# A change to a kernel

A Trainium2 kernel in Tile for eight cores. Each change is traced through the code before it is run; then its result is given, and at the end why.

## The inputs

From the reference program:

~~~python
kernel_name = 'mk_sandwich_d1_jaxref_r8_614a85'
_drawn_inputs = setup_float32
def setup_float32(seed: int=0):
    np.random.seed(seed)
    _w = jnp.asarray
    def _L0_attn_setup():
        import jax, jax.numpy as jnp
        import numpy as np
        DIM = 128
        key = jax.random.key(0)
        kx, kw = jax.random.split(key)
        x = jax.random.normal(kx, (4, 256, DIM), dtype=jnp.float32)
        W_qkv = jax.random.normal(kw, (3 * DIM, DIM), dtype=jnp.float32) * DIM ** (-0.5)
        return {'x': x, 'W_qkv': W_qkv}
    _L0_attn_in = _L0_attn_setup()
    def _L0_ffn_setup():
        import jax, jax.numpy as jnp
        import numpy as np
        D_IN, D_HID = (128, 512)
        def _ternary(key, shape):
            return jax.random.randint(key, shape, -1, 2).astype(jnp.float32)
        def _tlin(x, w, s):
            return jnp.einsum('bsi,oi->bso', x, w) * s
        key = jax.random.key(0)
        ks = jax.random.split(key, 12)
        inv = lambda fan: 1.0 / np.sqrt(fan).astype(np.float32)
        return {'x': jax.random.normal(ks[0], (4, 256, D_IN), dtype=jnp.float32), 'w1_w': _ternary(ks[1], (D_HID, D_IN)), 'w1_s': jax.random.uniform(ks[2], (D_HID,), dtype=jnp.float32) * inv(D_IN), 'w2_w': _ternary(ks[3], (D_HID, D_IN)), 'w2_s': jax.random.uniform(ks[4], (D_HID,), dtype=jnp.float32) * inv(D_IN), 'h1_w': _ternary(ks[5], (D_HID, D_HID)), 'h1_s': jax.random.uniform(ks[6], (D_HID,), dtype=jnp.float32) * inv(D_HID), 'h2_w': _ternary(ks[7], (D_HID, D_HID)), 'h2_s': jax.random.uniform(ks[8], (D_HID,), dtype=jnp.float32) * inv(D_HID), 'w3_w': _ternary(ks[9], (D_IN, D_HID)), 'w3_s': jax.random.uniform(ks[10], (D_IN,), dtype=jnp.float32) * inv(D_HID)}
    _L0_ffn_in = _L0_ffn_setup()
    _d = {'L0_attn_x': _L0_attn_in['x'], 'L0_attn_W_qkv': _L0_attn_in['W_qkv'], 'L0_ffn_w1_w': _L0_ffn_in['w1_w'], 'L0_ffn_w1_s': _L0_ffn_in['w1_s'], 'L0_ffn_w2_w': _L0_ffn_in['w2_w'], 'L0_ffn_w2_s': _L0_ffn_in['w2_s'], 'L0_ffn_h1_w': _L0_ffn_in['h1_w'], 'L0_ffn_h1_s': _L0_ffn_in['h1_s'], 'L0_ffn_h2_w': _L0_ffn_in['h2_w'], 'L0_ffn_h2_s': _L0_ffn_in['h2_s'], 'L0_ffn_w3_w': _L0_ffn_in['w3_w'], 'L0_ffn_w3_s': _L0_ffn_in['w3_s']}
    _x0 = _d['L0_attn_x']
    _d['L0_attn_x'] = jax.random.normal(jax.random.fold_in(jax.random.key(0), 1), (8, 256, 128), dtype=_x0.dtype)
    del _x0
    return _d
def setup_float32(seed=0):
    import zlib
    import numpy as np
    out = dict(_drawn_inputs(seed))
    spreads = {}
    factors = {}
    for name, (base, spread) in spreads.items():
        noise = np.random.default_rng([zlib.crc32(name.encode()), seed]).standard_normal(out[name].shape)
        drawn = base * np.exp(spread * noise) if base else spread * noise
        out[name] = jnp.asarray(drawn.astype(out[name].dtype))
    for name, factor in factors.items():
        out[name] = (out[name] * factor).astype(out[name].dtype)
    return out
def setup_inputs():
    return {k: jnp.asarray(v).astype(jnp.bfloat16) for k, v in setup_float32(0).items()}
~~~

## The kernel

This version passes the check below.

~~~python
import math
from concourse import bass, mybir
from concourse.kernels.custom_comms.operand import get_peer_info
from concourse.libnrt import PhysicalAddress
F32 = mybir.dt.float32
BF16 = mybir.dt.bfloat16
I32 = mybir.dt.int32
ALU = mybir.AluOpType
ACT = mybir.ActivationFunctionType
AX = mybir.AxisListType
ENG = mybir.EngineType
EPS = 1e-5
GROUPS = [list(range(8))]
def input_shard_spec():
    return {"L0_attn_x": (("core_a", "core_b", "hbm"), None, None)}
def kernel(tc, ins, outs):
    nc = tc.nc
    with (
        tc.sbuf_pool(name="const", bufs=1) as cp,
        tc.sbuf_pool(name="wk", bufs=2) as wk,
        tc.psum_pool(name="ps", bufs=1) as ps,
    ):
        every = cp.tile([128, 8, 256], BF16, name="every")
        with tc.manual_schedule():
            fin, ffn = attention(tc, nc, ins, cp, wk, ps)
            with tc.collective(replica_groups=GROUPS, shared_outs=[every[:]], sems=2) as cc:
                ffn()
                gather(tc, nc, cc, every, fin, outs[0])
def eps_columns():
    left = 128 * EPS
    cols = []
    for i in range(3):
        step = 2.0 ** (math.floor(math.log2(left ** 0.5)) - 7)
        e = step * math.floor(left ** 0.5 / step)
        cols.append(e)
        left -= e * e
    return cols
def root_of(arm):
    for pnc in range(8):
        pa = PhysicalAddress(arm.pa.node_id, arm.pa.rid, pnc)
        if pa.to_logical() == arm.logical - arm.logical % 8:
            return pa
    raise ValueError(arm)
def gather(tc, nc, cc, every, fin, out):
    for arm in tc.SwitchCoreId([ENG.Pool, ENG.SP], n=128):
        rank = arm.logical % 8
        root = root_of(arm)
        to = get_peer_info(arm.pa, root)
        if rank:
            for t in range(2):
                cc.remote_dma(every[:, rank, 128 * t:128 * t + 128], fin[:, t], remote_sem=cc.sems[rank // 4],
                              pid=to.peer_pid, routing_id=to.peer_routing_id, dma_engine_mask=to.peer_dma_mask)
            continue
        cc.wait_entry_barrier(synchronizes=[])
        nc.gpsimd.dma_start(out=out[0].rearrange("(p t) d -> p t d", t=2), in_=fin[:])
        arrivals = [0, 0]
        for pnc in range(8):
            pa = PhysicalAddress(arm.pa.node_id, arm.pa.rid, pnc)
            if pa.to_logical() % 8:
                arrivals[pa.to_logical() % 8 // 4] += 2 * get_peer_info(pa, root).peer_dma_mask.bit_count()
        for g, rows in enumerate((slice(1, 4), slice(4, 8))):
            cc.wait_inc(cc.sems[g], arrivals[g], acquire=[every[:, rows]])
            nc.sync.dma_start(out=out[rows].rearrange("r (p t) d -> p r (t d)", t=2), in_=every[:, rows])
def attention(tc, nc, ins, cp, wk, ps):
    V = nc.vector
    A = nc.scalar
    T = nc.tensor
    G = nc.gpsimd
    S = nc.sync
    wqkv = ins["L0_attn_W_qkv"]
    def bank(i, shape, name, dtype=F32):
        return ps.tile(shape, dtype, name=name, tag=f"bank{i}")
    xt = cp.tile([128, 2, 128], BF16, name="xt")
    S.dma_start(out=xt[:], in_=ins["L0_attn_x"][0].rearrange("(p t) d -> p t d", t=2))
    wq = cp.tile([128, 3, 128], BF16, name="wq")
    A.dma_start(out=wq[:], in_=wqkv[:, :].rearrange("(j e) d -> e j d", j=3))
    w3 = cp.tile([128, 512], BF16, name="w3")
    A.preload_act_table_set("natural_log_exp_and_others")
    wT = {n: cp.tile([128, 1 if n[0] == "w" else 4, 512], BF16, name=n + "T") for n in ("h1", "w1", "w2", "h2")}
    for n in wT:
        S.dma_start_transpose(out=wT[n][:], in_=ins[f"L0_ffn_{n}_w"][:, :])
    ones = cp.tile([128, 512], BF16, name="ones")
    V.memset(ones[:, 0:128], 1.0)
    V.memset(ones[:, 128:512], 1.0)
    vaug = cp.tile([128, 2, 132], BF16, name="vaug")
    for i, e in enumerate(eps_columns()):
        V.memset(vaug[:, :, 128 + i:129 + i], e)
    V.memset(vaug[:, :, 131:132], 1.0)
    ident = cp.tile([128, 128], BF16, name="ident")
    G.affine_select(out=ident[:], in_=ones[:, 0:128], compare_op=ALU.is_equal, fill=0.0, base=0,
                    pattern=[[-1, 128]], channel_multiplier=1)
    cen = cp.tile([128, 128], BF16, name="cen")
    V.tensor_scalar(cen[:], ident[:], -1.0 / 128, None, ALU.add)
    s3 = cp.tile([128, 1], BF16, name="s3")
    sb = {n: cp.tile([128, 512], BF16, name=n + "s") for n in wT}
    for n in wT:
        G.dma_start(out=sb[n][:], in_=ins[f"L0_ffn_{n}_s"][:].rearrange("(o c) -> o c", o=1).broadcast_to([128, 512]))
    G.dma_start(out=w3[:], in_=ins["L0_ffn_w3_w"][:, :])
    G.dma_start(out=s3[:], in_=ins["L0_ffn_w3_s"][:].rearrange("(p c) -> p c", c=1))
    ws = {n: cp.tile(list(wT[n].shape), BF16, name=n + "w") for n in wT}
    def scale(eng, n, k):
        eng.tensor_tensor(ws[n][:, k], wT[n][:, k], sb[n][:], ALU.mult)
    wb = bank(7, [128, 512], "wb")
    def heat(n, cols=512, rhs=ones):
        for _ in range(n):
            T.matmul(wb[:, 0:cols], ones[:, 0:128], rhs[:, 0:cols], start=True, stop=True)
    mv1 = cp.tile([128, 2, 2], F32, name="mv1")
    l1 = wk.tile([128, 2], F32, name="l1")
    r1 = wk.tile([128, 2], F32, name="r1")
    st1 = [wk.tile([128, 6], F32, name="st1") for _ in range(2)]
    V.bn_stats(out=st1[0][:], in_=xt[:, 0])
    V.bn_stats(out=st1[1][:], in_=xt[:, 1])
    for t in range(2):
        V.bn_aggr(out=mv1[:, t], in_=st1[t][:])
    for t in range(2):
        A.activation(l1[:, t:t + 1], mv1[:, t, 1:2], ACT.Ln, bias=EPS)
    for t in range(2):
        A.activation(r1[:, t:t + 1], l1[:, t:t + 1], ACT.Exp, scale=-0.5)
    negm = wk.tile([128, 2], F32, name="negm")
    V.tensor_scalar(negm[:], mv1[:, :, 0], -1.0, None, ALU.mult)
    v1e = wk.tile([128, 2], F32, name="v1e")
    V.tensor_scalar(v1e[:], mv1[:, :, 1], 1.0 + EPS, None, ALU.add)
    heat(5)
    m_ps = bank(0, [128, 128], "m_ps")
    T.matmul(m_ps[:], wq[:, 0], wq[:, 1], start=True, stop=True)
    wv_ps = bank(6, [128, 128], "wv_ps")
    T.matmul(wv_ps[:], wq[:, 2], cen[:], start=True, stop=True)
    msb = cp.tile([128, 128], BF16, name="msb")
    A.mul(msb[:], m_ps[:], 128.0 ** -0.5)
    heat(1, 256)
    xh = wk.tile([128, 2, 128], BF16, name="xh")
    xhT = cp.tile([128, 2, 128], BF16, name="xhT")
    tT = cp.tile([128, 2, 128], BF16, name="tT")
    for t in range(2):
        V.tensor_scalar(xh[:, t], xt[:, t], mv1[:, t, 0:1], r1[:, t:t + 1], ALU.subtract, ALU.mult)
    for t in range(2):
        xhT_ps = bank(2 + t, [128, 128], f"xhT_ps{t}", BF16)
        T.transpose(xhT_ps[:], xh[:, t], ident[:])
        (V.tensor_copy if t else A.copy)(xhT[:, t], xhT_ps[:])
    heat(2, 128)
    for t in range(2):
        t_ps = bank(4 + t, [128, 128], f"t_ps{t}")
        T.matmul(t_ps[:], msb[:], xhT[:, t], start=True, stop=True)
        (V.tensor_copy if t else A.copy)(tT[:, t], t_ps[:])
    wvT = cp.tile([128, 128], BF16, name="wvT")
    A.copy(wvT[:], wv_ps[:])
    xc = cp.tile([128, 2, 128], F32, name="xc")
    for t in range(2):
        A.activation(xc[:, t], xt[:, t], ACT.Identity, bias=negm[:, t:t + 1])
    s_ps = []
    st_ps = []
    heat(1, 48, tT[:, 0])
    for h in range(2):
        s_ps.append(bank(h, [128, 2, 128], f"s_ps{h}"))
        T.matmul(s_ps[h][:], tT[:, h], xhT[:], start=True, stop=True)
    v_ps = bank(6, [128, 2, 128], "v_ps")
    for t in range(2):
        T.matmul(v_ps[:, t], xhT[:, t], wvT[:], start=True, stop=True)
    for h in range(2):
        st_ps.append(bank(2 + h, [128, 2, 128], f"st_ps{h}"))
        for m in range(2):
            T.matmul(st_ps[h][:, m], xhT[:, m], tT[:, h], start=(m == 0), stop=False)
    A.copy(vaug[:, :, 0:128], v_ps[:])
    d3 = cp.tile([128, 128], BF16, name="d3")
    w3T = cp.tile([128, 4, 128], BF16, name="w3T")
    scale(G, "h1", 1)
    scale(G, "h1", 2)
    G.tensor_scalar(d3[:], cen[:], s3[:], 1.0, ALU.mult, ALU.mult)
    scale(G, "w1", 0)
    scale(G, "w2", 0)
    mx = [wk.tile([128, 1], F32, name="mx") for _ in range(2)]
    dg = [wk.tile([128, 128], BF16, name="dg") for _ in range(2)]
    for h in range(2):
        V.reduce_max(out=mx[h][:], in_=s_ps[h][:].rearrange("p a b -> p (a b)"), axis=AX.X)
    for h in range(2):
        V.tensor_scalar(dg[h][:], ident[:], mx[h][:], -1.0, ALU.mult, ALU.mult)
    scale(V, "h1", 0)
    pT = []
    for h in range(2):
        for m in range(2):
            T.matmul(st_ps[h][:, m], ones[:, 0:128], dg[h][:], start=False, stop=(m == 1))
        pT.append(wk.tile([128, 2, 128], BF16, name="pT"))
        A.activation(pT[h][:], st_ps[h][:], ACT.Exp)
    u = []
    ua = []
    for h in range(2):
        ua.append(bank((6, 2)[h], [128, 131], f"ua{h}"))
        u.append(bank(h, [128, 132], f"u{h}"))
        for m in range(2):
            T.matmul(ua[h][:], pT[h][:, m], vaug[:, m, 0:131], start=(m == 0), stop=(m == 1))
        for m in range(2):
            T.matmul(u[h][:], pT[h][:, m], vaug[:, m], start=(m == 0), stop=(m == 1))
    mu = wk.tile([128, 2], F32, name="mu")
    l2 = wk.tile([128, 2], F32, name="l2")
    r2 = wk.tile([128, 2], F32, name="r2")
    i2 = wk.tile([128, 2], F32, name="i2")
    q2 = wk.tile([128, 2], F32, name="q2")
    cr = wk.tile([128, 2], F32, name="cr")
    b3 = wk.tile([128, 2], F32, name="b3")
    l3 = wk.tile([128, 2], F32, name="l3")
    r3 = wk.tile([128, 2], F32, name="r3")
    hs = [slice(h, h + 1) for h in range(2)]
    for h in range(2):
        sq = wk.tile([128, 131], BF16, name="sq")
        A.activation(sq[:], ua[h][:], ACT.Square, scale=128.0 ** -0.5, accum_out=mu[:, hs[h]])
    for h in range(2):
        A.activation(l2[:, hs[h]], mu[:, hs[h]], ACT.Ln)
    for h in range(2):
        A.activation(r2[:, hs[h]], l2[:, hs[h]], ACT.Exp, scale=-0.5)
    for h in range(2):
        V.tensor_scalar(q2[:, hs[h]], u[h][:, 131:132], u[h][:, 131:132], -EPS, ALU.mult, ALU.mult)
        if h:
            V.reciprocal(out=i2[:], in_=mu[:])
        uc = wk.tile([128, 128], BF16, name="uc")
        V.scalar_tensor_tensor(uc[:], u[h][:, 0:128], 2.0 / 128, xc[:, h], ALU.mult, ALU.mult, accum_out=cr[:, hs[h]])
    V.tensor_tensor(b3[:], q2[:], i2[:], ALU.mult)
    V.tensor_tensor(b3[:], b3[:], v1e[:], ALU.add)
    V.tensor_tensor(cr[:], cr[:], r2[:], ALU.mult)
    V.tensor_tensor(b3[:], b3[:], cr[:], ALU.add)
    A.activation(l3[:], b3[:], ACT.Ln)
    A.activation(r3[:], l3[:], ACT.Exp, scale=-0.5)
    A.preload_act_table_set("silu_and_others")
    x2c = cp.tile([128, 2, 128], BF16, name="x2c")
    for h in range(2):
        V.scalar_tensor_tensor(x2c[:, h], u[h][:, 0:128], r2[:, hs[h]], xc[:, h], ALU.mult, ALU.add)
    p3 = bank(5, [128, 4, 128], "p3")
    heat(5, 128, uc)
    for k in range(4):
        T.matmul(p3[:, k], w3[:, 128 * k:128 * k + 128], d3[:], start=True, stop=True)
    x2 = cp.tile([128, 2, 128], F32, name="x2")
    def residual(h):
        V.scalar_tensor_tensor(x2[:, h], u[h][:, 0:128], r2[:, hs[h]], xt[:, h], ALU.mult, ALU.add)
    nT = cp.tile([128, 2, 128], BF16, name="nT")
    n = []
    n_ps = [bank(3, [128, 128], "n_ps0", BF16), bank(4, [128, 128], "n_ps1", BF16)]
    for t in range(2):
        xn = wk.tile([128, 128], BF16, name="xn")
        V.tensor_scalar(xn[:], x2c[:, t], r3[:, t:t + 1], None, ALU.mult)
        T.transpose(n_ps[t][:], xn[:], ident[:])
    heat(2, 128)
    for t in range(2):
        V.tensor_copy(nT[:, t], n_ps[t][:])
    fin = cp.tile([128, 2, 128], BF16, name="fin")
    def ffn():
        for k in range(2):
            scale(G, "h2", k)
        scale(V, "h1", 3)
        def up(w, h, b, lo, hi, name):
            t = bank(b, [128, hi - lo, 128], f"{name}_{h}{lo}")
            for c in range(lo, hi):
                T.matmul(t[:, c - lo], ws[w][:, 0, 128 * c:128 * c + 128], nT[:, h], start=True, stop=True)
            return {c: t[:, c - lo:hi - lo] for c in range(lo, hi)}
        a1 = [up("w1", 0, 6, 0, 4, "a1")]
        a2 = [up("w2", 0, 7, 0, 2, "a2")]
        a1.append(up("w1", 1, 3, 0, 4, "a1"))
        a2[0].update(up("w2", 0, 2, 2, 4, "a2"))
        a2.append(up("w2", 1, 4, 0, 4, "a2"))
        residual(0)
        residual(1)
        act = []
        for h in range(2):
            hh = wk.tile([128, 4, 128], BF16, name="hh")
            sg = wk.tile([128, 4, 128], BF16, name="sg")
            for lo, hi in ((0, 2), (2, 4)) if h == 0 else ((0, 4),):
                A.activation(sg[:, lo:hi], a1[h][lo][:, 0:hi - lo], ACT.Silu)
            for lo in (0, 2):
                V.tensor_tensor(hh[:, lo:lo + 2], a2[h][lo][:, 0:2], sg[:, lo:lo + 2], ALU.mult)
            act.append(hh)
        for k in range(2, 4):
            scale(V, "h2", k)
        A.preload_act_table_set("gelu_and_others")
        def hidden(w, rhs, name, banks, k_outer):
            where = {}
            for i, lo, hi in banks:
                t = bank(i, [128, hi - lo, 128], f"{name}{lo}")
                for c in range(lo, hi):
                    where[c] = (t, c - lo, c == lo, c == hi - 1)
            order = [(k, c) for k in range(4) for c in range(4)] if k_outer else [(k, c) for c in range(4) for k in range(4)]
            for k, c in order:
                t, j, first, last = where[c]
                T.matmul(t[:, j], w[:, k, 128 * c:128 * c + 128], rhs[:, k], start=(k == 0 and (first or not k_outer)),
                         stop=(k == 3 and (last or not k_outer)))
            return [(where[lo][0][:], lo, hi) for _, lo, hi in banks]
        def gelu(pieces, name):
            g = wk.tile([128, 4, 128], BF16, name=name)
            for piece, lo, hi in pieces:
                A.activation(g[:, lo:hi], piece, ACT.Gelu)
            return g
        def outp(g, y):
            for k in range(4):
                T.matmul(y[:], g[:, k], w3T[:, k], start=(k == 0), stop=(k == 3))
        g1 = []
        g2 = []
        p = hidden(ws["h1"], act[0], "b1_0", ((0, 0, 2), (1, 2, 4)), True)
        g1.append(gelu(p, "g1_0"))
        p = hidden(ws["h1"], act[1], "b1_1", ((6, 0, 2), (3, 2, 4)), True)
        g1.append(gelu(p, "g1_1"))
        V.tensor_copy(w3T[:], p3[:])
        p = hidden(ws["h2"], g1[0], "b2_0", ((7, 0, 4),), True)
        g2.append(gelu(p, "g2_0"))
        y = [bank(3, [128, 128], "y0"), bank(5, [128, 128], "y1")]
        p = hidden(ws["h2"], g1[1], "b2_1", ((4, 0, 2), (0, 2, 3), (1, 3, 4)), False)
        g2.append(gelu(p, "g2_1"))
        outp(g2[0], y[0])
        A.preload_act_table_set("natural_log_exp_and_others")
        outp(g2[1], y[1])
        ys = []
        mv4 = wk.tile([128, 2, 2], F32, name="mv4")
        for h in range(2):
            st4 = wk.tile([128, 6], F32, name="st4")
            ysb = wk.tile([128, 128], F32, name="ysb")
            V.bn_stats(out=st4[:], in_=y[h][:])
            if h:
                V.tensor_copy(ys[0][:], y[0][:])
            V.bn_aggr(out=mv4[:, h], in_=st4[:])
            ys.append(ysb)
        V.tensor_copy(ys[1][:], y[1][:])
        l4 = wk.tile([128, 2], F32, name="l4")
        r4 = wk.tile([128, 2], F32, name="r4")
        A.activation(l4[:], mv4[:, :, 1], ACT.Ln, bias=EPS)
        A.activation(r4[:], l4[:], ACT.Exp, scale=-0.5)
        for h in range(2):
            V.scalar_tensor_tensor(fin[:, h], ys[h][:], r4[:, h:h + 1], x2[:, h], ALU.mult, ALU.add)
    return fin, ffn
~~~

## The check

Each version is built for the chip and then run in the instruction-level simulator with its race detector on. The run must end, and the outputs must be finite and agree with the reference within bounds. A version can fail by a data race, a semaphore race, a deadlock, NaN or inf, wrong values, a read of memory that it has not written, or a refusal by the build. The simulator fills memory that was never written with NaN and refuses most reads of bytes that still belong to an earlier tile. Tile gives a tile its slot at its first write; tiles of one tag take their slots in the order in which the code first writes them, while other ready work may be reordered; a deadlock over slots is found when the kernel is built.

## Change 1, to the kernel above

~~~diff
--- before.py
+++ after.py
@@ -302,23 +302,14 @@
         p = hidden(ws["h2"], g1[1], "b2_1", ((4, 0, 2), (0, 2, 3), (1, 3, 4)), False)
         g2.append(gelu(p, "g2_1"))
         outp(g2[0], y[0])
-        A.preload_act_table_set("natural_log_exp_and_others")
         outp(g2[1], y[1])
-        ys = []
         mv4 = wk.tile([128, 2, 2], F32, name="mv4")
+        r4 = wk.tile([128, 2], F32, name="r4")
         for h in range(2):
             st4 = wk.tile([128, 6], F32, name="st4")
-            ysb = wk.tile([128, 128], F32, name="ysb")
             V.bn_stats(out=st4[:], in_=y[h][:])
-            if h:
-                V.tensor_copy(ys[0][:], y[0][:])
             V.bn_aggr(out=mv4[:, h], in_=st4[:])
-            ys.append(ysb)
-        V.tensor_copy(ys[1][:], y[1][:])
-        l4 = wk.tile([128, 2], F32, name="l4")
-        r4 = wk.tile([128, 2], F32, name="r4")
-        A.activation(l4[:], mv4[:, :, 1], ACT.Ln, bias=EPS)
-        A.activation(r4[:], l4[:], ACT.Exp, scale=-0.5)
+            G.tensor_scalar(r4[:, h:h + 1], mv4[:, h, 1:2], EPS, -0.5, ALU.add, ALU.pow)
         for h in range(2):
-            V.scalar_tensor_tensor(fin[:, h], ys[h][:], r4[:, h:h + 1], x2[:, h], ALU.mult, ALU.add)
+            V.scalar_tensor_tensor(fin[:, h], y[h][:], r4[:, h:h + 1], x2[:, h], ALU.mult, ALU.add)
     return fin, ffn
~~~

### Trace

1. The diff, in order.
- `A.preload_act_table_set("natural_log_exp_and_others")` between the two `outp` calls goes; no buffer is touched.
- `ys`, the two `ysb` tiles (tag `ysb`, pool `wk`, 2 slots) and the copies out of `y[0]` (bank3) and `y[1]` (bank5) go.
- `r4` ([128, 2] F32, pool `wk`) moves above the loop; `l4` goes with its Ln and Exp activations.
- New per h: `G.tensor_scalar(r4[:, h:h + 1], mv4[:, h, 1:2], EPS, -0.5, ALU.add, ALU.pow)` on GpSimd.
- The final `V.scalar_tensor_tensor` reads `y[h][:]` in PSUM in place of `ys[h][:]` in SBUF.

2. The new GpSimd operation: is each operand in a memory that GpSimd reaches? `mv4` comes from `wk.tile([128, 2, 2], F32, name="mv4")` and `r4` from `wk.tile([128, 2], F32, name="r4")`. `wk` is `tc.sbuf_pool`, so both are SBUF. The Trainium skill's GPSIMD page says this engine has no PSUM access; none is asked for. Shapes: the output `r4[:, 0:1]` is [128, 1], the input `mv4[:, 0, 1:2]` is [128, 1]; for h=1 columns 1:2 and `mv4[:, 1, 1:2]`. Both are inside their tiles. Partitions start at 0.

3. Is `tensor_scalar` with two immediates accepted on GpSimd? The kernel already issues `G.tensor_scalar(d3[:], cen[:], s3[:], 1.0, ALU.mult, ALU.mult)`, so the instruction itself with two ops exists on this engine. What is new is `ALU.add` followed by `ALU.pow` with fp32 immediates on an fp32 stream. The Trainium skill does not say whether GpSimd's ALU has `pow`. No printed line forbids it. This remains an unknown of the builder rather than a fault in the text.

4. Value of the new expression: (var + EPS) ** -0.5. The old code formed Ln(var + EPS), then Exp(-0.5 * l4), which is the same function. For column 1 of `bn_aggr`, the old `mv4[:, :, 1]` was also read as the variance, so the index agrees: h=0 reads element 1 and h=1 reads element 3 of the 4 per partition. Could the base be negative? The variance of 128 fp32 values is nonnegative up to rounding, and EPS is positive. The old Ln had the same domain. The output is fp32. The values close.

5. Does the mean matter? The final line is y * r4 + x2 with no mean subtracted, before and after. `d3` is `cen` scaled by `s3`, and `cen` is ident - 1/128, so `w3T` already centres its output over d. `mv4` mean is unused in both versions. Nothing there changes.

6. The PSUM operand of the final operation: `V.scalar_tensor_tensor(fin[:, h], y[h][:], r4[:, h:h + 1], x2[:, h], ALU.mult, ALU.add)`. Tensor inputs: `y[h]` in PSUM, `x2[:, h]` in SBUF (`cp`). The PSUM page allows at most one tensor input from PSUM for a VectorE instruction, and pointer scalars do not count; here the count is one. `r4` is SBUF fp32. Earlier lines have the same mix: `residual` passes `u[h][:, 0:128]` from PSUM, a [128, 1] scalar from SBUF, and an SBUF tensor. The output `fin` is bf16 in SBUF, not PSUM, so the 4-byte write rule does not apply.

7. Lifetime of the banks now that y is read later. `y[0]` is tag bank3 and `y[1]` is tag bank5. Is either tag written afterwards? After `y = [bank(3, ...), bank(5, ...)]` come `b2_1` on banks 4, 0 and 1, then the two `outp` calls. No later `bank(3...)` or `bank(5...)` appears; `heat` uses `wb` of bank 7 and is not called again in `ffn`. So no slot is handed on while y is held. Before y: bank3 held `b1_1` pieces 2:4, read by the gelu of `g1_1`; bank5 held `p3`, read by `V.tensor_copy(w3T[:], p3[:])`. Those are ahead in program order and unaltered.

8. Could two engines meet in bank 3 or 5? TensorE writes `y[0]` in 4 matmuls (k=0 start, k=3 stop), then VectorE reads it by `bn_stats` and later by the final operation. The same engine makes both reads, and the `y[1]` matmuls go to bank 5, which VectorE reads only after k=3. ScalarE no longer touches anything here. The GpSimd operation touches no bank. No pair is left over.

9. Cross-engine edges under `manual_schedule`. For h=0: V `bn_aggr` writes `mv4[:, 0]` → G reads `mv4[:, 0, 1:2]` → G writes `r4[:, 0:1]` → V reads it. For h=1: V writes `mv4[:, 1]` while G may be reading `mv4[:, 0]`; the bytes are disjoint (8 bytes each per partition). Tile generates semaphores from tile access history for each of these, whatever the schedule mode. Does manual order form a cycle? The V queue is bn_stats0, bn_aggr0, bn_stats1, bn_aggr1, final0, final1; the G queue is pow0, pow1. pow0 needs aggr0, pow1 needs aggr1, and final0 follows both in V. No wait points backwards.

10. What else sits on the G queue? In `ffn` no other G instruction is issued before these. Afterwards, for rank 0, `nc.gpsimd.dma_start(out=out[0]..., in_=fin[:])` and `cc.wait_entry_barrier`; for other ranks, the `remote_dma`. These follow in program order and depend on `fin`, which depends on pow1, ahead of them. Nothing makes pow wait on a DMA behind it. Two pows write separate columns on the same partitions, each core on its own 16, so the warning about Q7 cores reading each other's partitions does not bite.

11. Slots of `wk`, bufs=2. `r4` is first written by pow0; one tile of that name exists. `st4` has two tiles for two slots. `ysb` and `l4` vanish, so space falls. Moving the `r4` declaration has no effect on its slot.

12. Removed preload: which ScalarE function needed that set at the tail? Only Ln and Exp, both gone. The last ACT instruction is the gelu of `g2_1`, under `gelu_and_others`. The first preload, at the kernel's head, remains for `l1`. No ACTIVATE is left under a wrong set.

13. First reads: `r4` columns 0 and 1 are both written before final0 and final1. `x2` is written by `residual(0)` and `residual(1)` in `ffn`. `fin` gets both halves before `gather` reads `fin[:]`. All bytes have writers.

14. Precision: y was copied as fp32 to fp32 before, so reading it directly gives identical numbers; only r4 may shift by table error, toward the exact value.

15. Forecast: a pass. The riskiest new access is the read of `y[h]` straight from banks 3 and 5, closed by the absence of any later user of those tags after `y = [bank(3, [128, 128], "y0"), bank(5, [128, 128], "y1")]` and by the single PSUM input of the final line. The remaining doubt is a refusal of `ALU.pow` on GpSimd, which no printed line supports.

Verdict before the run: it passes the check (chance of passing: 88 in 100).

### Result

The version was refused by the build.

~~~text
AssertionError: tensor_scalar on nc.gpsimd: op0=add and op1=pow must each be one of bypass, add, subtract, mult, max, min, is_equal, is_gt, is_ge, is_le, is_lt, the Pool engine's TENSOR_SCALAR op set (neuron-cc: NCC_IXCG966 "Instruction engine check failed (Pool)"; a bit-vector op pair is a Vector-engine-only form there, NCC_IBIR766). not_equal and the bit-vector ops run on nc.vector.tensor_scalar; divide, pow, mod and abs_max on neither engine's tensor_scalar
~~~

## Trying a fix

The build refuses `G.tensor_scalar(r4[:, h:h + 1], mv4[:, h, 1:2], EPS, -0.5, ALU.add, ALU.pow)`: op0=add is in the Pool set, op1=pow is not, and the message excludes pow from the Vector engine's `tensor_scalar` too, so moving the line to `V` cures nothing. Step 3 left the op open. No other line uses `ALU.pow`. The repair must supply (var + EPS) ** -0.5 from accepted operations. The kernel does so for `r1`: Ln with `bias=EPS`, then Exp with `scale=-0.5`, on ScalarE. These two activations replace the faulty line, and the preload that the change dropped along with them returns before `outp(g2[1], y[1])`. The removal of `ys` and its copies, and the direct reads of `y[h]`, stay.

~~~diff
--- before.py
+++ after.py
@@ -303,4 +303,5 @@
         g2.append(gelu(p, "g2_1"))
         outp(g2[0], y[0])
+        A.preload_act_table_set("natural_log_exp_and_others")
         outp(g2[1], y[1])
         mv4 = wk.tile([128, 2, 2], F32, name="mv4")
@@ -310,5 +311,7 @@
             V.bn_stats(out=st4[:], in_=y[h][:])
             V.bn_aggr(out=mv4[:, h], in_=st4[:])
-            G.tensor_scalar(r4[:, h:h + 1], mv4[:, h, 1:2], EPS, -0.5, ALU.add, ALU.pow)
+        l4 = wk.tile([128, 2], F32, name="l4")
+        A.activation(l4[:], mv4[:, :, 1], ACT.Ln, bias=EPS)
+        A.activation(r4[:], l4[:], ACT.Exp, scale=-0.5)
         for h in range(2):
             V.scalar_tensor_tensor(fin[:, h], y[h][:], r4[:, h:h + 1], x2[:, h], ALU.mult, ALU.add)
~~~

No `pow` remains, and Ln and Exp take the operands and table set of the passing kernel. Both `bn_aggr` writes precede Ln; Exp precedes both final operations, so no wait points backwards. `l4` and `r4` need no more space than before the change. The remaining new risk is the direct read of `y[h]`: banks 3 and 5 have no later writer, each final operation has one PSUM tensor input, and `residual` already uses that form. A second hidden fault looks unlikely. Chance of passing: 96 in 100.

The patched version passed the check.

The run confirms that the build accepts the version once `ALU.pow` is gone, and that the direct reads of `y[h]` pass the check with Ln and Exp in place; it was not run on a chip. The patch cures the fault. It gives up part of the change: the power on GpSimd and the dropped preload. The removal of `ys` stays. No other printed line needs the same mending.

## Why change 1 failed

The rule that decides is a rule of the builder, given in its message: both ops of a Pool `tensor_scalar` must come from a fixed set, whatever the operands and memories are. The assertion fires when the instruction is built, at the first trip, h=0. Before the change these lines were safe because the kernel held no power op: it formed the same value with Ln and Exp on ScalarE.

On a chip. The build refuses this version, so no program exists and nothing reaches a chip.

The trace in hindsight. Step 3 went wrong. It accepted the instruction because `G.tensor_scalar(d3[:], cen[:], s3[:], 1.0, ALU.mult, ALU.mult)` exists, yet that line shows only mult on this engine. It then wrote "No printed line forbids it" and left the matter as an unknown of the builder, which rests on the absence of a rule. Step 15 named the refusal and dismissed it as one that "no printed line supports", while calling the `y[h]` PSUM read the riskiest access. The patched version keeps that read and passes.

The printed code showed what was new: no other line uses `ALU.pow`, and the G compute lines use only mult, in `tensor_scalar` and `tensor_tensor`, and `is_equal` in `affine_select`. The op set itself became visible only in the message.

Step 10's statement that no other G instruction is issued in `ffn` before these is false: the first thing `ffn` does is to call `scale(G, "h2", k)` for k = 0 and 1, which puts two `tensor_tensor` instructions on the G queue ahead of the new ones. Step 10 also says that `cc.wait_entry_barrier` depends on `fin`; the printed call, `cc.wait_entry_barrier(synchronizes=[])`, names no buffer, and of rank 0's Pool lines only the DMA reads `fin`. The refusal does not depend on either point.

To carry over. When a change moves arithmetic to another engine, check each op of the new instruction against that engine's op set for that instruction form; a line with the same instruction and other ops does not show that the new op is accepted.
